# A change to a kernel

A Trainium2 kernel in raw Bass. Each change is traced through the code before it is run; then its result is given, and at the end why.

## The inputs

The reference program's inputs, by name, type and shape:

~~~text
x: float32 [64, 128, 256]
adj: float32 [128, 128]
L0_gnn_Wq: float32 [256, 256]
L0_gnn_Wk: float32 [256, 256]
L0_gnn_Wv: float32 [256, 256]
L1_gnn_w_qkv: float32 [256, 768]
L1_gnn_w_proj: float32 [256, 256]
L1_gnn_b_proj: float32 [256]
L1_gnn_ln_gamma: float32 [256]
L1_gnn_ln_beta: float32 [256]
~~~

## The kernel

This version passes the check below.

~~~python
import concourse.bass as bass
from concourse import mybir
from contextlib import ExitStack
def gnn_two_layer_kernel(nc, x, adj, wq0, wk0, wv0, w_qkv, w_proj, b_proj, gamma, beta, out):
    fp32 = mybir.dt.float32
    f32r = mybir.dt.float32r
    ALU = mybir.AluOpType
    ACT = mybir.ActivationFunctionType
    BATCH, N, D = x.shape
    H = 8
    HD = D // H
    S = 2
    C = D // 128
    R = 128 // HD
    J = S * C
    PAIRS = BATCH // S
    HALF = C * S * N // 2
    EPS = 1e-5
    SCALE = float(HD) ** -0.5
    MASKED = 1e30
    LOOP_FROM, LOOP_TO = 6, PAIRS - 2
    x_pairs = x.rearrange("(p s) n d -> p n s d", s=S)
    out_pairs = out.rearrange("(p s) n d -> p n s d", s=S)
    ctx = ExitStack()
    with ctx:
        def sb(name, shape, dt=fp32):
            return ctx.enter_context(nc.sbuf_tensor(name, shape, dt))
        def sem(name):
            return ctx.enter_context(nc.semaphore(name))
        wq0_sb = sb("wq0_sb", [128, C, D])
        wk0_sb = sb("wk0_sb", [128, C, D])
        wv0_sb = sb("wv0_sb", [128, C, D])
        wqkv_sb = sb("wqkv_sb", [128, C, 3 * D])
        wproj_sb = sb("wproj_sb", [128, C, D])
        adj_sb = sb("adj_sb", [N, N])
        bias_bc = sb("bias_bc", [128, D])
        bias2 = sb("bias2", [128, S, D])
        gamma_bc = sb("gamma_bc", [128, D])
        beta_bc = sb("beta_bc", [128, D])
        beta2 = sb("beta2", [128, S, D])
        ident = sb("ident", [128, 128])
        mask_sb = sb("mask_sb", [N, N])
        eps_c = sb("eps_c", [128, S])
        mhalf_c = sb("mhalf_c", [128, S])
        m_hi = sb("m_hi", [128, C, D], f32r)
        m_lo = sb("m_lo", [128, C, D], f32r)
        wu_hi = sb("wu_hi", [128, C, S, D + N], f32r)
        wu_lo = sb("wu_lo", [128, C, S, D + N], f32r)
        wqk_hi = sb("wqk_hi", [128, C, 2 * D], f32r)
        wqk_lo = sb("wqk_lo", [128, C, 2 * D], f32r)
        wv1_hi = sb("wv1_hi", [128, C, D], f32r)
        wv1_lo = sb("wv1_lo", [128, C, D], f32r)
        wp_hi = sb("wp_hi", [128, C, D], f32r)
        wp_lo = sb("wp_lo", [128, C, D], f32r)
        x_sb = [sb(f"x_sb{b}", [N, S, D]) for b in range(2)]
        xT_hi = sb("xT_hi", [128, C, S, N], f32r)
        xT_lo = sb("xT_lo", [128, C, S, N], f32r)
        v0_sb = sb("v0_sb", [N, S, D])
        relm = sb("relm", [N, S, N])
        sq_junk = sb("sq_junk", [N, S, N])
        ssq = sb("ssq", [N, S])
        rnorm = sb("rnorm", [N, S])
        y0 = sb("y0", [N, S, D])
        st0 = sb("st0", [N, S, 6])
        mv0 = sb("mv0", [N, S, 2])
        ve0 = sb("ve0", [N, S])
        rstd0 = sb("rstd0", [N, S])
        x1 = [sb(f"x1_{b}", [N, S, D]) for b in range(2)]
        x1b = [sb(f"x1b_{b}", [N, S, D]) for b in range(2)]
        x1T_hi = sb("x1T_hi", [128, C, S, N], f32r)
        x1T_lo = sb("x1T_lo", [128, C, S, N], f32r)
        qT = sb("qT", [128, C, S, N])
        kT = sb("kT", [128, C, S, N])
        v1 = [sb(f"v1_{b}", [N, S, D]) for b in range(2)]
        nmax = sb("nmax", [N, R, J])
        rsum = sb("rsum", [N, R, J])
        rinv = sb("rinv", [N, R, J])
        prob = [sb(f"prob{b}", [N, R, J, N]) for b in range(2)]
        pT = sb("pT", [N, R, J, N])
        oT_hi = sb("oT_hi", [128, S, C, N], f32r)
        oT_lo = sb("oT_lo", [128, S, C, N], f32r)
        o_sb = sb("o_sb", [N, S, D])
        ores = sb("ores", [N, S, D])
        og = sb("og", [N, S, D])
        y1 = sb("y1", [N, S, D])
        st1 = sb("st1", [N, S, 6])
        mv1 = sb("mv1", [N, S, 2])
        ve1 = sb("ve1", [N, S])
        rstd1 = sb("rstd1", [N, S])
        st2 = sb("st2", [N, S, 6])
        mv2 = sb("mv2", [N, S, 2])
        ve2 = sb("ve2", [N, S])
        rstd2 = sb("rstd2", [N, S])
        x2 = [sb(f"x2_{b}", [N, S, D]) for b in range(2)]
        score = [ctx.enter_context(nc.psum_tensor(f"score{r}", [128, J, N], fp32)) for r in range(R)]
        work = [ctx.enter_context(nc.psum_tensor(f"work{b}", [128, 512], fp32)) for b in range(4)]
        vr_bank, v1_bank, rt_bank = [work[0], work[1]], work[2], work[3]
        o0_bank, xT_bank, pT_bank = work[0], work[1], [work[2], work[3], work[1], work[0]]
        u_bank, ot_bank, x1T_bank, pr_bank = work[2], work[3], work[0], work[1]
        q_bank, k_bank = work[3], work[2]
        weights_loaded = sem("weights_loaded")
        ident_zeroed = sem("ident_zeroed")
        ident_ready = sem("ident_ready")
        pool_consts = sem("pool_consts")
        m_made = sem("m_made")
        wvT_made = sem("wvT_made")
        setup_step = sem("setup_step")
        setup_done = sem("setup_done")
        x_loaded = [sem(f"x_loaded{b}") for b in range(2)]
        x2_stored = [sem(f"x2_stored{b}") for b in range(2)]
        xT_made = sem("xT_made")
        u_made = sem("u_made")
        vr_made = [sem(f"vr_made{s}") for s in range(S)]
        rel_made = sem("rel_made")
        o0_made = sem("o0_made")
        x1T_made = sem("x1T_made")
        q_made = sem("q_made")
        k_made = sem("k_made")
        v1_made = sem("v1_made")
        scores_made = sem("scores_made")
        pT_made = [sem(f"pT_made{r}") for r in range(R)]
        oT_made = sem("oT_made")
        pr_made = sem("pr_made")
        xT_hi_done = sem("xT_hi_done")
        u_hi_done = sem("u_hi_done")
        v0_done = [sem(f"v0_done{s}") for s in range(S)]
        ssq_done = sem("ssq_done")
        x1T_hi_done = sem("x1T_hi_done")
        q_done = sem("q_done")
        k_done = sem("k_done")
        v1_done = sem("v1_done")
        exp_done = [sem(f"exp_done{r}") for r in range(R)]
        pT_done = [sem(f"pT_done{r}") for r in range(R)]
        oT_hi_done = sem("oT_hi_done")
        xT_lo_done = sem("xT_lo_done")
        u_lo_done = sem("u_lo_done")
        relm_done = [sem(f"relm_done{s}") for s in range(S)]
        y0_done = sem("y0_done")
        st0_done = sem("st0_done")
        mv0_done = sem("mv0_done")
        x1_done = sem("x1_done")
        x1T_lo_done = sem("x1T_lo_done")
        max_done = [sem(f"max_done{r}") for r in range(R)]
        rinv_done = [sem(f"rinv_done{r}") for r in range(R)]
        oT_lo_done = sem("oT_lo_done")
        o_done = sem("o_done")
        st1_done = sem("st1_done")
        mv1_done = sem("mv1_done")
        og_done = sem("og_done")
        y1_done = sem("y1_done")
        st2_done = sem("st2_done")
        mv2_done = sem("mv2_done")
        x2_done = sem("x2_done")
        rnorm_done = sem("rnorm_done")
        ve0_done = sem("ve0_done")
        rstd0_done = sem("rstd0_done")
        x1b_done = sem("x1b_done")
        prob_done = [sem(f"prob_done{r}") for r in range(R)]
        ores_done = sem("ores_done")
        ve1_done = sem("ve1_done")
        rstd1_done = sem("rstd1_done")
        ve2_done = sem("ve2_done")
        rstd2_done = sem("rstd2_done")
        def wait(eng, semaphore, count):
            if not (isinstance(count, int) and count <= 0):
                eng.wait_ge(semaphore, count)
        def counts(eng, t):
            kept = {}
            def count(c):
                if isinstance(t, int):
                    return min(t + c, PAIRS)
                if c not in kept:
                    kept[c] = eng.snap(t + c)
                return kept[c]
            return count
        def dma_count(eng, t, c, b):
            if isinstance(t, int):
                return 8 * (t + c - b) + 16
            return eng.snap(8 * t + (8 * (c - b) + 16))
        def run_steps(eng, step):
            for t in range(LOOP_FROM):
                step(t, t % 2)
            with eng.Fori(LOOP_FROM, LOOP_TO - 1, 2) as t:
                step(t, 0)
                step(t + 1, 1)
            for t in range(LOOP_TO, PAIRS + 3):
                step(t, t % 2)
        def present(t, c):
            return not isinstance(t, int) or 0 <= t + c < PAIRS
        block = ctx.enter_context(nc.Block())
        @block.sync
        def _(sp):
            for dst, src in ((adj_sb, adj),
                             (wq0_sb, wq0.rearrange("(c p) n -> p c n", p=128)),
                             (wk0_sb, wk0.rearrange("(c p) n -> p c n", p=128)),
                             (wv0_sb, wv0.rearrange("(c p) n -> p c n", p=128)),
                             (wqkv_sb, w_qkv.rearrange("(c p) n -> p c n", p=128)),
                             (wproj_sb, w_proj.rearrange("(c p) n -> p c n", p=128)),
                             (bias_bc, b_proj.rearrange("(a n) -> a n", a=1).to_broadcast([128, D])),
                             (gamma_bc, gamma.rearrange("(a n) -> a n", a=1).to_broadcast([128, D])),
                             (beta_bc, beta.rearrange("(a n) -> a n", a=1).to_broadcast([128, D]))):
                sp.dma_start(dst[:], src).then_inc(weights_loaded, 16)
            for b in range(2):
                sp.dma_start(x_sb[b][:], x_pairs[b]).then_inc(x_loaded[b], 16)
            def step(t, b):
                count = counts(sp, t)
                if present(t, 2):
                    wait(sp, y0_done, count(1))
                    sp.dma_start(x_sb[b][:], x_pairs[t + 2]).then_inc(x_loaded[b], 16)
                if present(t, -3):
                    wait(sp, x2_done, count(-2))
                    sp.dma_start(out_pairs[t - 3], x2[1 - b][:]).then_inc(x2_stored[1 - b], 16)
            run_steps(sp, step)
            for b in range(2):
                sp.wait_ge(x2_stored[b], 16 * PAIRS // 2)
        @block.gpsimd
        def _(pool):
            nc.gpsimd.memset(ident[:], 0.0).then_inc(ident_zeroed, 1)
            nc.gpsimd.memset(eps_c[:], EPS).then_inc(pool_consts, 1)
            nc.gpsimd.memset(mhalf_c[:], -0.5).then_inc(pool_consts, 1)
            pool.wait_ge(ident_zeroed, 1)
            nc.gpsimd.affine_select(out=ident[:], in_=ident[:], compare_op=ALU.not_equal, fill=1.0, base=0,
                                    pattern=[[-1, 128]], channel_multiplier=1).then_inc(ident_ready, 1)
            pool.wait_ge(pool_consts, 2)
            pool.wait_ge(setup_done, 1)
            def inv_sqrt(mv, ve, ve_done, rstd, rstd_done, mv_ready, value):
                wait(pool, mv_ready, value)
                nc.gpsimd.tensor_tensor(ve[:], mv[:, :, 1], eps_c[:], ALU.add).then_inc(ve_done, 1)
                wait(pool, ve_done, value)
                nc.gpsimd.tensor_tensor(rstd[:], ve[:], mhalf_c[:], ALU.pow).then_inc(rstd_done, 1)
            def step(t, b):
                count = counts(pool, t)
                A, B, CC = present(t, 0), present(t, -1), present(t, -2)
                def normalise(r, c):
                    p = prob[(1 - b) if c == 0 else b]
                    wait(pool, rinv_done[r], count(c))
                    nc.gpsimd.tensor_tensor(p[:, r], p[:, r], rinv[:, r].unsqueeze(2).to_broadcast([N, J, N]),
                                            ALU.mult).then_inc(prob_done[r], 1)
                if CC:
                    normalise(R - 1, -1)
                if A:
                    wait(pool, ssq_done, count(1))
                    nc.gpsimd.tensor_tensor(rnorm[:], ssq[:], mhalf_c[:], ALU.pow).then_inc(rnorm_done, 1)
                if present(t, -3):
                    inv_sqrt(mv2, ve2, ve2_done, rstd2, rstd2_done, mv2_done, count(-2))
                if A:
                    inv_sqrt(mv0, ve0, ve0_done, rstd0, rstd0_done, mv0_done, count(1))
                if B:
                    wait(pool, x1_done, count(0))
                    wait(pool, ores_done, count(-2))
                    nc.gpsimd.tensor_tensor(x1b[1 - b][:], x1[1 - b][:], beta2[:], ALU.add).then_inc(x1b_done, 1)
                if B:
                    normalise(0, 0)
                    normalise(1, 0)
                if CC:
                    wait(pool, o_done, count(-1))
                    nc.gpsimd.tensor_tensor(ores[:], o_sb[:], x1b[b][:], ALU.add).then_inc(ores_done, 1)
                    inv_sqrt(mv1, ve1, ve1_done, rstd1, rstd1_done, mv1_done, count(-1))
                if B:
                    normalise(2, 0)
            run_steps(pool, step)
        @block.scalar
        def _(act):
            act.wait_ge(setup_done, 1)
            def copy_xT(count):
                wait(act, xT_made, count(2))
                nc.scalar.copy(xT_hi[:].rearrange("p c s n -> p (c s n)"), xT_bank[:]).then_inc(xT_hi_done, 1)
            def copy_u(count):
                wait(act, u_made, count(2))
                nc.scalar.copy(wu_hi[:, :, :, D:D + N],
                               u_bank[:].rearrange("p (c s n) -> p c s n", c=C, s=S)).then_inc(u_hi_done, 1)
            def step(t, b):
                count = counts(act, t)
                A, B, CC, NEXT = present(t, 0), present(t, -1), present(t, -2), present(t, 1)
                def copy_v0(s):
                    wait(act, relm_done[s], count(1))
                    wait(act, o0_made, count(0))
                    nc.scalar.copy(v0_sb[:, s], vr_bank[s][:, 0:D]).then_inc(v0_done[s], 1)
                def copy_pT(r):
                    wait(act, pT_made[r], count(-1))
                    wait(act, oT_made, count(-2))
                    nc.scalar.copy(pT[:, r].rearrange("p j n -> p (j n)"), pT_bank[r][:]).then_inc(pT_done[r], 1)
                def exps(r):
                    wait(act, max_done[r], count(0))
                    wait(act, pT_made[r], count(-2))
                    for j in range(J):
                        last = nc.scalar.activation(prob[1 - b][:, r, j], score[r][:, j], ACT.Exp,
                                                    bias=nmax[:, r, j:j + 1], scale=-1.0,
                                                    accum_out=rsum[:, r, j:j + 1])
                    last.then_inc(exp_done[r], 1)
                if A:
                    copy_v0(0)
                    copy_v0(1)
                if B:
                    wait(act, v1_made, count(0))
                    wait(act, oT_made, count(-2))
                    nc.scalar.copy(v1[1 - b][:].rearrange("p s n -> p (s n)"), v1_bank[:]).then_inc(v1_done, 1)
                if A:
                    wait(act, rel_made, count(1))
                    for s in range(S):
                        last = nc.scalar.activation(sq_junk[:, s], rt_bank[:, s * N:(s + 1) * N], ACT.Square,
                                                    accum_out=ssq[:, s:s + 1])
                    last.then_inc(ssq_done, 1)
                if NEXT:
                    copy_xT(count)
                if CC:
                    for r in range(R):
                        copy_pT(r)
                if B:
                    exps(0)
                if CC:
                    wait(act, oT_made, count(-1))
                    wait(act, pr_made, count(-2))
                    nc.scalar.copy(oT_hi[:].rearrange("p s c n -> p (s c n)"), ot_bank[:]).then_inc(oT_hi_done, 1)
                if NEXT:
                    copy_u(count)
                if A:
                    wait(act, x1T_made, count(1))
                    nc.scalar.copy(x1T_hi[:].rearrange("p c s n -> p (c s n)"), x1T_bank[:]).then_inc(x1T_hi_done, 1)
                if B:
                    exps(1)
                    exps(2)
                if A:
                    wait(act, q_made, count(1))
                    nc.scalar.copy(qT[:].rearrange("p c s n -> p (c s n)"), q_bank[:]).then_inc(q_done, 1)
                if B:
                    exps(3)
                if A:
                    wait(act, k_made, count(1))
                    nc.scalar.copy(kT[:].rearrange("p c s n -> p (c s n)"), k_bank[:]).then_inc(k_done, 1)
            copy_xT(lambda c: 1)
            copy_u(lambda c: 1)
            run_steps(act, step)
        @block.vector
        def _(dve):
            steps = [0]
            def in_turn(instruction):
                steps[0] += 1
                instruction.then_inc(setup_step, 1)
                dve.wait_ge(setup_step, steps[0])
            def split(hi, lo, full):
                in_turn(nc.vector.tensor_copy(hi, full))
                in_turn(nc.vector.tensor_tensor(lo, full, hi.bitcast(fp32), ALU.subtract))
            dve.wait_ge(weights_loaded, 9 * 16)
            dve.wait_ge(ident_ready, 1)
            nc.vector.tensor_scalar(mask_sb[:], adj_sb[:], 0.0, MASKED, ALU.is_equal, ALU.mult)
            nc.vector.tensor_copy(bias2[:], bias_bc[:].unsqueeze(1).to_broadcast([128, S, D]))
            nc.vector.tensor_copy(beta2[:], beta_bc[:].unsqueeze(1).to_broadcast([128, S, D]))
            in_turn(nc.vector.tensor_scalar(wqkv_sb[:, :, 0:D], wqkv_sb[:, :, 0:D], -SCALE, None, ALU.mult))
            split(wqk_hi[:], wqk_lo[:], wqkv_sb[:, :, 0:2 * D])
            split(wv1_hi[:], wv1_lo[:], wqkv_sb[:, :, 2 * D:3 * D])
            split(wp_hi[:], wp_lo[:], wproj_sb[:])
            dve.wait_ge(m_made, 1)
            split(m_hi[:], m_lo[:], work[0][:].rearrange("p (c n) -> p c n", c=C))
            dve.wait_ge(wvT_made, 1)
            for s in range(S):
                split(wu_hi[:, :, s, 0:D], wu_lo[:, :, s, 0:D], work[1][:].rearrange("p (c n) -> p c n", c=C))
            nc.vector.memset(st0[:], 0.0).then_inc(setup_done, 1)
            def split_xT(value):
                wait(dve, xT_hi_done, value)
                nc.vector.tensor_tensor(xT_lo[:].rearrange("p c s n -> p (c s n)"), xT_bank[:],
                                        xT_hi[:].bitcast(fp32).rearrange("p c s n -> p (c s n)"),
                                        ALU.subtract).then_inc(xT_lo_done, 1)
            def split_u(value):
                wait(dve, u_hi_done, value)
                nc.vector.tensor_tensor(wu_lo[:, :, :, D:D + N],
                                        u_bank[:].rearrange("p (c s n) -> p c s n", c=C, s=S),
                                        wu_hi[:, :, :, D:D + N].bitcast(fp32), ALU.subtract).then_inc(u_lo_done, 1)
            split_xT(1)
            split_u(1)
            def step(t, b):
                count = counts(dve, t)
                def norm_stats(y, st, mv, st_done, mv_done, value):
                    for s in range(S):
                        last = nc.vector.bn_stats(st[:, s], y[:, s])
                    last.then_inc(st_done, 1)
                    dve.wait_ge(setup_done, 1)
                    wait(dve, st_done, value)
                    for s in range(S):
                        last = nc.vector.bn_aggr(mv[:, s], st[:, s])
                    last.then_inc(mv_done, 1)
                def maxes(r):
                    dve.wait_ge(setup_done, 1)
                    if r == 0:
                        wait(dve, scores_made, count(0))
                    for j in range(J):
                        last = nc.vector.tensor_tensor_reduce(out=score[r][:, j], in0=score[r][:, j], in1=mask_sb[:],
                                                              scale=1.0, scalar=3e38, op0=ALU.add, op1=ALU.min,
                                                              accum_out=nmax[:, r, j:j + 1])
                    last.then_inc(max_done[r], 1)
                def inverses(r, c):
                    wait(dve, exp_done[r], count(c))
                    wait(dve, prob_done[r], count(c - 1))
                    nc.vector.reciprocal(rinv[:, r], rsum[:, r]).then_inc(rinv_done[r], 1)
                def mask_rel(s):
                    wait(dve, vr_made[s], count(1))
                    nc.vector.tensor_tensor(relm[:, s], vr_bank[s][:, D:D + N], adj_sb[:],
                                            ALU.mult).then_inc(relm_done[s], 1)
                A, B, CC, NEXT = present(t, 0), present(t, -1), present(t, -2), present(t, 1)
                LAST = present(t, -3)
                if A:
                    mask_rel(0)
                    mask_rel(1)
                if CC:
                    inverses(R - 1, -1)
                if LAST:
                    wait(dve, og_done, count(-2))
                    wait(dve, rstd1_done, count(-2))
                    wait(dve, ores_done, count(-2))
                    for s in range(S):
                        last = nc.vector.scalar_tensor_tensor(y1[:, s], og[:, s], rstd1[:, s:s + 1], ores[:, s],
                                                              ALU.mult, ALU.add)
                    last.then_inc(y1_done, 1)
                    wait(dve, y1_done, count(-2))
                    norm_stats(y1, st2, mv2, st2_done, mv2_done, count(-2))
                if B:
                    maxes(0)
                if NEXT:
                    split_xT(count(2))
                if A:
                    wait(dve, o0_made, count(1))
                    wait(dve, rnorm_done, count(1))
                    for s in range(S):
                        last = nc.vector.scalar_tensor_tensor(y0[:, s], o0_bank[:, s * D:(s + 1) * D], rnorm[:, s:s + 1],
                                                              x_sb[b][:, s], ALU.mult, ALU.add)
                    last.then_inc(y0_done, 1)
                    wait(dve, y0_done, count(1))
                    norm_stats(y0, st0, mv0, st0_done, mv0_done, count(1))
                if B:
                    maxes(1)
                if A:
                    wait(dve, rstd0_done, count(1))
                    wait(dve, x1b_done, count(-1))
                    for s in range(S):
                        last = nc.vector.tensor_scalar(x1[b][:, s], y0[:, s], mv0[:, s, 0:1], rstd0[:, s:s + 1],
                                                       ALU.subtract, ALU.mult)
                    last.then_inc(x1_done, 1)
                if LAST:
                    wait(dve, rstd2_done, count(-2))
                    wait(dve, x2_stored[1 - b], dma_count(dve, t, -5, 1 - b))
                    for s in range(S):
                        last = nc.vector.tensor_scalar(x2[1 - b][:, s], y1[:, s], mv2[:, s, 0:1], rstd2[:, s:s + 1],
                                                       ALU.subtract, ALU.mult)
                    last.then_inc(x2_done, 1)
                if CC:
                    wait(dve, oT_hi_done, count(-1))
                    nc.vector.tensor_tensor(oT_lo[:].rearrange("p s c n -> p (s c n)"), ot_bank[:],
                                            oT_hi[:].bitcast(fp32).rearrange("p s c n -> p (s c n)"),
                                            ALU.subtract).then_inc(oT_lo_done, 1)
                if B:
                    inverses(0, 0)
                    maxes(2)
                if A:
                    wait(dve, x1T_hi_done, count(1))
                    nc.vector.tensor_tensor(x1T_lo[:].rearrange("p c s n -> p (c s n)"), x1T_bank[:],
                                            x1T_hi[:].bitcast(fp32).rearrange("p c s n -> p (c s n)"),
                                            ALU.subtract).then_inc(x1T_lo_done, 1)
                if NEXT:
                    split_u(count(2))
                if B:
                    maxes(3)
                    inverses(1, 0)
                if CC:
                    wait(dve, pr_made, count(-1))
                    wait(dve, ores_done, count(-2))
                    nc.vector.tensor_tensor(o_sb[:].rearrange("p s n -> p (s n)"), pr_bank[:],
                                            bias2[:].rearrange("p s n -> p (s n)"), ALU.add).then_inc(o_done, 1)
                    wait(dve, o_done, count(-1))
                    norm_stats(o_sb, st1, mv1, st1_done, mv1_done, count(-1))
                    wait(dve, mv1_done, count(-1))
                    for s in range(S):
                        last = nc.vector.scalar_tensor_tensor(og[:, s], o_sb[:, s], mv1[:, s, 0:1], gamma_bc[:],
                                                              ALU.subtract, ALU.mult)
                    last.then_inc(og_done, 1)
                if B:
                    inverses(2, 0)
            run_steps(dve, step)
        @block.tensor
        def _(pe):
            pe.wait_ge(weights_loaded, 9 * 16)
            pe.wait_ge(ident_ready, 1)
            for a in range(C):
                for e in range(C):
                    last = nc.tensor.matmul(work[0][:, a * D:(a + 1) * D], wq0_sb[:, e, a * 128:(a + 1) * 128],
                                            wk0_sb[:, e, :], start=(e == 0), stop=(e == C - 1))
            last.then_inc(m_made, 1)
            for c in range(C):
                for e in range(C):
                    last = nc.tensor.transpose(work[1][:, c * D + e * 128:c * D + (e + 1) * 128],
                                               wv0_sb[:, e, c * 128:(c + 1) * 128], ident[:])
            last.then_inc(wvT_made, 1)
            pe.wait_ge(setup_done, 1)
            def matmul_split(bank, passes, before_last=None):
                for n, (l, r) in enumerate(passes):
                    if n == 2 and before_last is not None:
                        before_last()
                    for c in range(C):
                        last = nc.tensor.matmul(bank, l(c), r(c), start=(n == 0 and c == 0),
                                                stop=(n == 2 and c == C - 1))
                return last
            def weights_times(bank, w_hi, w_lo, at, a_hi, a_lo, before_last=None):
                def weights(w):
                    return lambda c: w[:, c, at:at + 128]
                def tokens(a):
                    return lambda c: a[:, c].rearrange("p s n -> p (s n)")
                return matmul_split(bank, [(weights(w_hi), tokens(a_hi)), (weights(w_lo), tokens(a_hi)),
                                           (weights(w_hi), tokens(a_lo))], before_last)
            def transpose_x(src, bank, made):
                for c in range(C):
                    for s in range(S):
                        last = nc.tensor.transpose(bank[:, (c * S + s) * N:(c * S + s + 1) * N],
                                                   src[:, s, c * 128:(c + 1) * 128], ident[:])
                last.then_inc(made, 1)
            def project_u(u, count):
                if u == 0:
                    wait(pe, xT_hi_done, count(2))
                last = weights_times(u_bank[:, u * S * N:(u + 1) * S * N], m_hi, m_lo, u * 128, xT_hi, xT_lo,
                                     lambda: wait(pe, xT_lo_done, count(2)) if u == 0 else None)
                if u == C - 1:
                    last.then_inc(u_made, 1)
            pe.wait_ge(x_loaded[0], 16)
            transpose_x(x_sb[0], xT_bank, xT_made)
            for u in range(C):
                project_u(u, lambda c: c - 1)
            def step(t, b):
                count = counts(pe, t)
                def scores(s, c):
                    j = s * C + c
                    for r in range(R):
                        last = nc.tensor.matmul(score[r][:, j], qT[HD * r:HD * (r + 1), c, s, :],
                                                kT[HD * r:HD * (r + 1), c, s, :], start=True, stop=True)
                    return last
                def transpose_probs(r):
                    wait(pe, prob_done[r], count(-1))
                    for j in range(J):
                        last = nc.tensor.transpose(pT_bank[r][:, j * N:(j + 1) * N], prob[b][:, r, j], ident[:])
                    last.then_inc(pT_made[r], 1)
                def values1(s):
                    last = matmul_split(v1_bank[:, s * D:(s + 1) * D],
                                        [(lambda c: x1T_hi[:, c, s], lambda c: wv1_hi[:, c]),
                                         (lambda c: x1T_hi[:, c, s], lambda c: wv1_lo[:, c]),
                                         (lambda c: x1T_lo[:, c, s], lambda c: wv1_hi[:, c])])
                    if s == S - 1:
                        last.then_inc(v1_made, 1)
                def values_rel(s):
                    if s == 0:
                        wait(pe, u_hi_done, count(1))
                    else:
                        wait(pe, o_done, count(-2))
                    last = matmul_split(vr_bank[s][:, 0:D + N],
                                        [(lambda c: xT_hi[:, c, s], lambda c: wu_hi[:, c, s]),
                                         (lambda c: xT_lo[:, c, s], lambda c: wu_hi[:, c, s]),
                                         (lambda c: xT_hi[:, c, s], lambda c: wu_lo[:, c, s])],
                                        lambda: wait(pe, u_lo_done, count(1)) if s == 0 else None)
                    last.then_inc(vr_made[s], 1)
                A, B, CC, NEXT = present(t, 0), present(t, -1), present(t, -2), present(t, 1)
                if A:
                    values_rel(0)
                    values_rel(1)
                if B:
                    for r in range(R):
                        wait(pe, exp_done[r], count(-1))
                    wait(pe, q_done, count(0))
                    wait(pe, k_done, count(0))
                    scores(0, 0)
                    scores(0, 1)
                    values1(0)
                    values1(1)
                if A:
                    for s in range(S):
                        wait(pe, relm_done[s], count(1))
                        last = nc.tensor.transpose(rt_bank[:, s * N:(s + 1) * N], relm[:, s], ident[:])
                    last.then_inc(rel_made, 1)
                if B:
                    scores(1, 0)
                    scores(1, 1).then_inc(scores_made, 1)
                if NEXT:
                    wait(pe, x_loaded[1 - b], dma_count(pe, t, 1, 1 - b))
                    wait(pe, v0_done[1], count(1))
                    transpose_x(x_sb[1 - b], xT_bank, xT_made)
                if A:
                    for s in range(S):
                        wait(pe, v0_done[s], count(1))
                        last = nc.tensor.matmul(o0_bank[:, s * D:(s + 1) * D], relm[:, s], v0_sb[:, s],
                                                start=True, stop=True)
                    last.then_inc(o0_made, 1)
                if CC:
                    wait(pe, v1_done, count(0))
                    transpose_probs(0)
                    wait(pe, ssq_done, count(1))
                    transpose_probs(1)
                    wait(pe, xT_lo_done, count(2))
                    if not A:
                        wait(pe, o_done, count(-2))
                    transpose_probs(2)
                    wait(pe, y0_done, count(1))
                    transpose_probs(3)
                if NEXT:
                    if CC:
                        wait(pe, pT_done[0], count(-1))
                    elif B:
                        wait(pe, v1_done, count(0))
                    project_u(0, count)
                if CC:
                    for r in range(R):
                        wait(pe, pT_done[r], count(-1))
                    for s in range(S):
                        for c in range(C):
                            j = s * C + c
                            for r in range(R):
                                h = c * R + r
                                last = nc.tensor.matmul(ot_bank[HD * r:HD * (r + 1), j * N:(j + 1) * N],
                                                        v1[b][:, s, h * HD:(h + 1) * HD], pT[:, r, j],
                                                        start=True, stop=True)
                    last.then_inc(oT_made, 1)
                if NEXT:
                    for u in range(1, C):
                        project_u(u, count)
                if A:
                    wait(pe, x1_done, count(1))
                    transpose_x(x1[b], x1T_bank, x1T_made)
                if CC:
                    wait(pe, oT_hi_done, count(-1))
                    for s in range(S):
                        last = matmul_split(pr_bank[:, s * D:(s + 1) * D],
                                            [(lambda c: oT_hi[:, s, c], lambda c: wp_hi[:, c]),
                                             (lambda c: oT_hi[:, s, c], lambda c: wp_lo[:, c]),
                                             (lambda c: oT_lo[:, s, c], lambda c: wp_hi[:, c])],
                                            lambda: wait(pe, oT_lo_done, count(-1)) if s == 0 else None)
                    last.then_inc(pr_made, 1)
                if A:
                    wait(pe, x1T_hi_done, count(1))
                    for part, bank, made in ((0, q_bank, q_made), (1, k_bank, k_made)):
                        if part == 1:
                            wait(pe, u_lo_done, count(2))
                        for u in range(C):
                            last = weights_times(bank[:, u * S * N:(u + 1) * S * N], wqk_hi, wqk_lo,
                                                 part * D + u * 128, x1T_hi, x1T_lo,
                                                 lambda: wait(pe, x1T_lo_done, count(1)) if part + u == 0 else None)
                        last.then_inc(made, 1)
            run_steps(pe, step)
_INS = ['x', 'adj', 'L0_gnn_Wq', 'L0_gnn_Wk', 'L0_gnn_Wv', 'L1_gnn_w_qkv', 'L1_gnn_w_proj',
        'L1_gnn_b_proj', 'L1_gnn_ln_gamma', 'L1_gnn_ln_beta']
_OUTS = [((64, 128, 256), 'float32')]
def kernel(**inputs):
    import numpy as _np
    import concourse.bacc as _bacc
    from concourse import mybir as _mybir
    from concourse.bass_utils import run_bass_kernel_spmd as _run
    nc = _bacc.Bacc("TRN2", target_bir_lowering=False, num_devices=1)
    arrays, args = {}, []
    for name in _INS:
        a = _np.ascontiguousarray(inputs[name])
        arrays[f"in_{name}_dram"] = a
        args.append(nc.dram_tensor(f"in_{name}_dram", a.shape, _mybir.dt.from_np(a.dtype), kind="ExternalInput").ap())
    for i, (shape, dtype) in enumerate(_OUTS):
        dt = _mybir.dt.from_np(_np.dtype(dtype))
        args.append(nc.dram_tensor(f"out_{i}_dram", shape, dt, kind="ExternalOutput").ap())
    gnn_two_layer_kernel(nc, *args)
    r = _run(nc, [arrays], core_ids=[0])
    got = tuple(r.results[0][f"out_{i}_dram"] for i in range(len(_OUTS)))
    return got[0]
~~~

## The check

Each version is built for the chip and then run in the instruction-level simulator with its race detector on. The run must end, and the outputs must be finite and agree with the reference within bounds. A version can fail by a data race, a semaphore race, a deadlock, NaN or inf, wrong values, a read of memory that it has not written, or a refusal by the build. The simulator fills memory that was never written with NaN and refuses most reads of bytes that still belong to an earlier tile.

## Change 1, to the kernel above

~~~diff
--- before.py
+++ after.py
@@ -33,10 +33,8 @@
         wqkv_sb = sb("wqkv_sb", [128, C, 3 * D])
         wproj_sb = sb("wproj_sb", [128, C, D])
         adj_sb = sb("adj_sb", [N, N])
-        bias_bc = sb("bias_bc", [128, D])
         bias2 = sb("bias2", [128, S, D])
         gamma_bc = sb("gamma_bc", [128, D])
-        beta_bc = sb("beta_bc", [128, D])
         beta2 = sb("beta2", [128, S, D])
         ident = sb("ident", [128, 128])
         mask_sb = sb("mask_sb", [N, N])
@@ -98,14 +96,29 @@
         o0_bank, xT_bank, pT_bank = work[0], work[1], [work[2], work[3], work[1], work[0]]
         u_bank, ot_bank, x1T_bank, pr_bank = work[2], work[3], work[0], work[1]
         q_bank, k_bank = work[3], work[2]
-        weights_loaded = sem("weights_loaded")
+        wqk0_loaded = sem("wqk0_loaded")
+        wv0_loaded = sem("wv0_loaded")
+        adj_loaded = sem("adj_loaded")
+        wqkv_loaded = sem("wqkv_loaded")
+        wproj_loaded = sem("wproj_loaded")
+        vectors_loaded = sem("vectors_loaded")
         ident_zeroed = sem("ident_zeroed")
         ident_ready = sem("ident_ready")
         pool_consts = sem("pool_consts")
+        mask_made = sem("mask_made")
         m_made = sem("m_made")
+        m_hi_done = sem("m_hi_done")
+        m_lo_done = sem("m_lo_done")
         wvT_made = sem("wvT_made")
-        setup_step = sem("setup_step")
-        setup_done = sem("setup_done")
+        wvT_hi_done = sem("wvT_hi_done")
+        wvT_lo_done = sem("wvT_lo_done")
+        wq_scaled = sem("wq_scaled")
+        wqk_hi_done = sem("wqk_hi_done")
+        wqk_lo_done = sem("wqk_lo_done")
+        wv1_hi_done = sem("wv1_hi_done")
+        wv1_lo_done = sem("wv1_lo_done")
+        wp_hi_done = sem("wp_hi_done")
+        wp_lo_done = sem("wp_lo_done")
         x_loaded = [sem(f"x_loaded{b}") for b in range(2)]
         x2_stored = [sem(f"x2_stored{b}") for b in range(2)]
         xT_made = sem("xT_made")
@@ -187,21 +200,27 @@
                 step(t, t % 2)
         def present(t, c):
             return not isinstance(t, int) or 0 <= t + c < PAIRS
+        def first(t, c):
+            return isinstance(t, int) and t == c
         block = ctx.enter_context(nc.Block())
         @block.sync
         def _(sp):
-            for dst, src in ((adj_sb, adj),
-                             (wq0_sb, wq0.rearrange("(c p) n -> p c n", p=128)),
-                             (wk0_sb, wk0.rearrange("(c p) n -> p c n", p=128)),
-                             (wv0_sb, wv0.rearrange("(c p) n -> p c n", p=128)),
-                             (wqkv_sb, w_qkv.rearrange("(c p) n -> p c n", p=128)),
-                             (wproj_sb, w_proj.rearrange("(c p) n -> p c n", p=128)),
-                             (bias_bc, b_proj.rearrange("(a n) -> a n", a=1).to_broadcast([128, D])),
-                             (gamma_bc, gamma.rearrange("(a n) -> a n", a=1).to_broadcast([128, D])),
-                             (beta_bc, beta.rearrange("(a n) -> a n", a=1).to_broadcast([128, D]))):
-                sp.dma_start(dst[:], src).then_inc(weights_loaded, 16)
-            for b in range(2):
-                sp.dma_start(x_sb[b][:], x_pairs[b]).then_inc(x_loaded[b], 16)
+            def chunks(w):
+                return w.rearrange("(c p) n -> p c n", p=128)
+            def on_all_rows(v):
+                return v.rearrange("(a n) -> a n", a=1).to_broadcast([128, D])
+            sp.dma_start(wq0_sb[:], chunks(wq0)).then_inc(wqk0_loaded, 16)
+            sp.dma_start(wk0_sb[:], chunks(wk0)).then_inc(wqk0_loaded, 16)
+            sp.dma_start(x_sb[0][:], x_pairs[0]).then_inc(x_loaded[0], 16)
+            sp.dma_start(wv0_sb[:], chunks(wv0)).then_inc(wv0_loaded, 16)
+            sp.dma_start(adj_sb[:], adj).then_inc(adj_loaded, 16)
+            sp.dma_start(wqkv_sb[:], chunks(w_qkv)).then_inc(wqkv_loaded, 16)
+            sp.dma_start(x_sb[1][:], x_pairs[1]).then_inc(x_loaded[1], 16)
+            sp.dma_start(wproj_sb[:], chunks(w_proj)).then_inc(wproj_loaded, 16)
+            sp.dma_start(gamma_bc[:], on_all_rows(gamma)).then_inc(vectors_loaded, 16)
+            for s in range(S):
+                sp.dma_start(bias2[:, s], on_all_rows(b_proj)).then_inc(vectors_loaded, 16)
+                sp.dma_start(beta2[:, s], on_all_rows(beta)).then_inc(vectors_loaded, 16)
             def step(t, b):
                 count = counts(sp, t)
                 if present(t, 2):
@@ -221,8 +240,9 @@
             pool.wait_ge(ident_zeroed, 1)
             nc.gpsimd.affine_select(out=ident[:], in_=ident[:], compare_op=ALU.not_equal, fill=1.0, base=0,
                                     pattern=[[-1, 128]], channel_multiplier=1).then_inc(ident_ready, 1)
+            pool.wait_ge(wqkv_loaded, 16)
+            nc.gpsimd.tensor_scalar(wqkv_sb[:, :, 0:D], wqkv_sb[:, :, 0:D], -SCALE, None, ALU.mult).then_inc(wq_scaled, 1)
             pool.wait_ge(pool_consts, 2)
-            pool.wait_ge(setup_done, 1)
             def inv_sqrt(mv, ve, ve_done, rstd, rstd_done, mv_ready, value):
                 wait(pool, mv_ready, value)
                 nc.gpsimd.tensor_tensor(ve[:], mv[:, :, 1], eps_c[:], ALU.add).then_inc(ve_done, 1)
@@ -248,6 +268,8 @@
                 if B:
                     wait(pool, x1_done, count(0))
                     wait(pool, ores_done, count(-2))
+                    if first(t, 1):
+                        pool.wait_ge(vectors_loaded, 5 * 16)
                     nc.gpsimd.tensor_tensor(x1b[1 - b][:], x1[1 - b][:], beta2[:], ALU.add).then_inc(x1b_done, 1)
                 if B:
                     normalise(0, 0)
@@ -261,7 +283,8 @@
             run_steps(pool, step)
         @block.scalar
         def _(act):
-            act.wait_ge(setup_done, 1)
+            def split_hi(hi, full, done):
+                nc.scalar.copy(hi, full).then_inc(done, 1)
             def copy_xT(count):
                 wait(act, xT_made, count(2))
                 nc.scalar.copy(xT_hi[:].rearrange("p c s n -> p (c s n)"), xT_bank[:]).then_inc(xT_hi_done, 1)
@@ -291,6 +314,12 @@
                 if A:
                     copy_v0(0)
                     copy_v0(1)
+                    if first(t, 0):
+                        act.wait_ge(wqkv_loaded, 16)
+                        split_hi(wv1_hi[:], wqkv_sb[:, :, 2 * D:3 * D], wv1_hi_done)
+                    if first(t, 1):
+                        act.wait_ge(wproj_loaded, 16)
+                        split_hi(wp_hi[:], wproj_sb[:], wp_hi_done)
                 if B:
                     wait(act, v1_made, count(0))
                     wait(act, oT_made, count(-2))
@@ -329,33 +358,20 @@
                     wait(act, k_made, count(1))
                     nc.scalar.copy(kT[:].rearrange("p c s n -> p (c s n)"), k_bank[:]).then_inc(k_done, 1)
             copy_xT(lambda c: 1)
+            act.wait_ge(m_made, 1)
+            split_hi(m_hi[:], work[0][:].rearrange("p (c n) -> p c n", c=C), m_hi_done)
+            act.wait_ge(wvT_made, 1)
+            for s in range(S):
+                split_hi(wu_hi[:, :, s, 0:D], work[3][:].rearrange("p (c n) -> p c n", c=C), wvT_hi_done)
             copy_u(lambda c: 1)
+            act.wait_ge(wq_scaled, 1)
+            split_hi(wqk_hi[:], wqkv_sb[:, :, 0:2 * D], wqk_hi_done)
             run_steps(act, step)
         @block.vector
         def _(dve):
-            steps = [0]
-            def in_turn(instruction):
-                steps[0] += 1
-                instruction.then_inc(setup_step, 1)
-                dve.wait_ge(setup_step, steps[0])
-            def split(hi, lo, full):
-                in_turn(nc.vector.tensor_copy(hi, full))
-                in_turn(nc.vector.tensor_tensor(lo, full, hi.bitcast(fp32), ALU.subtract))
-            dve.wait_ge(weights_loaded, 9 * 16)
-            dve.wait_ge(ident_ready, 1)
-            nc.vector.tensor_scalar(mask_sb[:], adj_sb[:], 0.0, MASKED, ALU.is_equal, ALU.mult)
-            nc.vector.tensor_copy(bias2[:], bias_bc[:].unsqueeze(1).to_broadcast([128, S, D]))
-            nc.vector.tensor_copy(beta2[:], beta_bc[:].unsqueeze(1).to_broadcast([128, S, D]))
-            in_turn(nc.vector.tensor_scalar(wqkv_sb[:, :, 0:D], wqkv_sb[:, :, 0:D], -SCALE, None, ALU.mult))
-            split(wqk_hi[:], wqk_lo[:], wqkv_sb[:, :, 0:2 * D])
-            split(wv1_hi[:], wv1_lo[:], wqkv_sb[:, :, 2 * D:3 * D])
-            split(wp_hi[:], wp_lo[:], wproj_sb[:])
-            dve.wait_ge(m_made, 1)
-            split(m_hi[:], m_lo[:], work[0][:].rearrange("p (c n) -> p c n", c=C))
-            dve.wait_ge(wvT_made, 1)
-            for s in range(S):
-                split(wu_hi[:, :, s, 0:D], wu_lo[:, :, s, 0:D], work[1][:].rearrange("p (c n) -> p c n", c=C))
-            nc.vector.memset(st0[:], 0.0).then_inc(setup_done, 1)
+            def split_lo(lo, full, hi, hi_done, done, value=1):
+                dve.wait_ge(hi_done, value)
+                nc.vector.tensor_tensor(lo, full, hi.bitcast(fp32), ALU.subtract).then_inc(done, 1)
             def split_xT(value):
                 wait(dve, xT_hi_done, value)
                 nc.vector.tensor_tensor(xT_lo[:].rearrange("p c s n -> p (c s n)"), xT_bank[:],
@@ -367,6 +383,12 @@
                                         u_bank[:].rearrange("p (c s n) -> p c s n", c=C, s=S),
                                         wu_hi[:, :, :, D:D + N].bitcast(fp32), ALU.subtract).then_inc(u_lo_done, 1)
             split_xT(1)
+            split_lo(m_lo[:], work[0][:].rearrange("p (c n) -> p c n", c=C), m_hi[:], m_hi_done, m_lo_done)
+            for s in range(S):
+                split_lo(wu_lo[:, :, s, 0:D], work[3][:].rearrange("p (c n) -> p c n", c=C), wu_hi[:, :, s, 0:D],
+                         wvT_hi_done, wvT_lo_done, S)
+            dve.wait_ge(adj_loaded, 16)
+            nc.vector.tensor_scalar(mask_sb[:], adj_sb[:], 0.0, MASKED, ALU.is_equal, ALU.mult).then_inc(mask_made, 1)
             split_u(1)
             def step(t, b):
                 count = counts(dve, t)
@@ -374,13 +396,13 @@
                     for s in range(S):
                         last = nc.vector.bn_stats(st[:, s], y[:, s])
                     last.then_inc(st_done, 1)
-                    dve.wait_ge(setup_done, 1)
+                    dve.wait_ge(mask_made, 1)
                     wait(dve, st_done, value)
                     for s in range(S):
                         last = nc.vector.bn_aggr(mv[:, s], st[:, s])
                     last.then_inc(mv_done, 1)
                 def maxes(r):
-                    dve.wait_ge(setup_done, 1)
+                    dve.wait_ge(mask_made, 1)
                     if r == 0:
                         wait(dve, scores_made, count(0))
                     for j in range(J):
@@ -401,6 +423,10 @@
                 if A:
                     mask_rel(0)
                     mask_rel(1)
+                    if first(t, 0):
+                        split_lo(wqk_lo[:], wqkv_sb[:, :, 0:2 * D], wqk_hi[:], wqk_hi_done, wqk_lo_done)
+                    if first(t, 1):
+                        split_lo(wp_lo[:], wproj_sb[:], wp_hi[:], wp_hi_done, wp_lo_done)
                 if CC:
                     inverses(R - 1, -1)
                 if LAST:
@@ -460,7 +486,11 @@
                 if B:
                     maxes(3)
                     inverses(1, 0)
-                if CC:
+                if first(t, 0):
+                    split_lo(wv1_lo[:], wqkv_sb[:, :, 2 * D:3 * D], wv1_hi[:], wv1_hi_done, wv1_lo_done)
+                if CC:
+                    if first(t, 2):
+                        dve.wait_ge(vectors_loaded, 5 * 16)
                     wait(dve, pr_made, count(-1))
                     wait(dve, ores_done, count(-2))
                     nc.vector.tensor_tensor(o_sb[:].rearrange("p s n -> p (s n)"), pr_bank[:],
@@ -477,19 +507,6 @@
             run_steps(dve, step)
         @block.tensor
         def _(pe):
-            pe.wait_ge(weights_loaded, 9 * 16)
-            pe.wait_ge(ident_ready, 1)
-            for a in range(C):
-                for e in range(C):
-                    last = nc.tensor.matmul(work[0][:, a * D:(a + 1) * D], wq0_sb[:, e, a * 128:(a + 1) * 128],
-                                            wk0_sb[:, e, :], start=(e == 0), stop=(e == C - 1))
-            last.then_inc(m_made, 1)
-            for c in range(C):
-                for e in range(C):
-                    last = nc.tensor.transpose(work[1][:, c * D + e * 128:c * D + (e + 1) * 128],
-                                               wv0_sb[:, e, c * 128:(c + 1) * 128], ident[:])
-            last.then_inc(wvT_made, 1)
-            pe.wait_ge(setup_done, 1)
             def matmul_split(bank, passes, before_last=None):
                 for n, (l, r) in enumerate(passes):
                     if n == 2 and before_last is not None:
@@ -518,10 +535,25 @@
                                      lambda: wait(pe, xT_lo_done, count(2)) if u == 0 else None)
                 if u == C - 1:
                     last.then_inc(u_made, 1)
+            pe.wait_ge(wqk0_loaded, 2 * 16)
+            for a in range(C):
+                for e in range(C):
+                    last = nc.tensor.matmul(work[0][:, a * D:(a + 1) * D], wq0_sb[:, e, a * 128:(a + 1) * 128],
+                                            wk0_sb[:, e, :], start=(e == 0), stop=(e == C - 1))
+            last.then_inc(m_made, 1)
+            pe.wait_ge(ident_ready, 1)
             pe.wait_ge(x_loaded[0], 16)
             transpose_x(x_sb[0], xT_bank, xT_made)
+            pe.wait_ge(wv0_loaded, 16)
+            for c in range(C):
+                for e in range(C):
+                    last = nc.tensor.transpose(work[3][:, c * D + e * 128:c * D + (e + 1) * 128],
+                                               wv0_sb[:, e, c * 128:(c + 1) * 128], ident[:])
+            last.then_inc(wvT_made, 1)
+            pe.wait_ge(m_lo_done, 1)
             for u in range(C):
                 project_u(u, lambda c: c - 1)
+            pe.wait_ge(wvT_lo_done, S)
             def step(t, b):
                 count = counts(pe, t)
                 def scores(s, c):
@@ -564,6 +596,8 @@
                     wait(pe, k_done, count(0))
                     scores(0, 0)
                     scores(0, 1)
+                    if first(t, 1):
+                        pe.wait_ge(wv1_lo_done, 1)
                     values1(0)
                     values1(1)
                 if A:
@@ -621,6 +655,8 @@
                     transpose_x(x1[b], x1T_bank, x1T_made)
                 if CC:
                     wait(pe, oT_hi_done, count(-1))
+                    if first(t, 2):
+                        pe.wait_ge(wp_lo_done, 1)
                     for s in range(S):
                         last = matmul_split(pr_bank[:, s * D:(s + 1) * D],
                                             [(lambda c: oT_hi[:, s, c], lambda c: wp_hi[:, c]),
@@ -630,6 +666,8 @@
                     last.then_inc(pr_made, 1)
                 if A:
                     wait(pe, x1T_hi_done, count(1))
+                    if first(t, 0):
+                        pe.wait_ge(wqk_lo_done, 1)
                     for part, bank, made in ((0, q_bank, q_made), (1, k_bank, k_made)):
                         if part == 1:
                             wait(pe, u_lo_done, count(2))
~~~

### Trace

1. The diff, in order.
   - SBUF: `bias_bc` and `beta_bc` go.
   - Semaphores: `weights_loaded`, `setup_step`, `setup_done` go; 18 come: six load semaphores, `mask_made`, and pairs for m, wvT, wqk, wv1, wp plus `wq_scaled`.
   - `first(t, c)` is added.
   - SP: loads reordered; bias2 and beta2 are filled by DMA, two halves each.
   - Pool: scales `wqkv_sb[:, :, 0:D]`; waits for the vectors at t=1.
   - ACT: makes every hi half: m and wvT (now work[3]) and wqk before the steps, wv1 at t=0, wp at t=1.
   - DVE: makes the lo halves; mask moves; the st0 memset goes; `setup_done` becomes `mask_made`; vectors wait at t=2.
   - PE: set-up moves after the helpers, wvT goes to work[3]; new waits at t=0, 1, 2.

2. Load counts. `wqk0_loaded` gets 2 increments of 16 and PE waits for 32. `vectors_loaded` gets 1 + 2 + 2 = 5 and both waiters ask for `5 * 16` = 80. The others get one and are awaited at 16. The Trainium skill's DMA page says an intermediate value does not tell which bytes have landed; every wait here asks for the full total, so sharing is harmless.

3. Who writes bias2, beta2 and gamma_bc before use? Pool reads beta2 first at t=1 (B first true there), after `pool.wait_ge(vectors_loaded, 5 * 16)`. DVE reads bias2 at t=2, the first CC, under its own wait; gamma_bc is read later in that same block. bias2[:, 0] and [:, 1] are both filled, for all 128 rows.

4. PE set-up. It waits for wq0 and wk0 and writes m to work[0]. `ident_ready` comes before the first transpose, and `x_loaded[0]` before x is read. x goes to work[1], then wvT to work[3] after `wv0_loaded`. `pe.wait_ge(m_lo_done, 1)` stands before project_u, which writes u to work[2].

5. Does any bank meet two engines in set-up? ACT reads work[1] after `xT_made`, work[0] after `m_made`, work[3] after `wvT_made`, work[2] after `u_made`. DVE reads work[1] after `xT_hi_done`, work[0] after `m_hi_done`, work[3] after `wvT_hi_done` reaches S=2, work[2] after `u_hi_done`. The first DVE split_lo of wvT asks for 2, so ACT has finished both of its reads of work[3]. Each bank passes PE, ACT, DVE in turn.

6. When does PE write those banks again? In step 0, values_rel(0) writes work[0]: PE has waited for `m_lo_done`. values_rel(1) writes work[1]; its `wait(pe, o_done, count(-2))` is skipped, but project_u waited for `xT_lo_done` at 1. relm transposes write work[3], after `pe.wait_ge(wvT_lo_done, S)`. project_u writes work[2] after `u_lo_done` at 1, and k after `u_lo_done` at 2. Closed for all four.

7. values_rel operands at t=0. wu_hi columns 0:D: `wvT_lo_done` = 2 implies both ACT writes. wu_lo 0:D: the same. Columns D:D+N: `u_hi_done` 1, then `u_lo_done` 1 before the third pass. DVE may still be writing wu_lo D:D+N during pass two? Passes are hi·hi, xT_lo·wu_hi, then xT_hi·wu_lo after `before_last`; wu_lo is touched only in the third. For s=1 the PE queue has already passed that wait.

8. Pool's scaling. `pool.wait_ge(wqkv_loaded, 16)` precedes the in-place multiply on columns 0:D, SBUF only, so the rule against GpSimd in PSUM is respected; fp32 single-input with an immediate is the same call form DVE used. ACT reads 0:2D only after `wq_scaled`. DVE reads 0:2D after `wqk_hi_done`, hence after Pool. ACT's read of 2D:3D at t=0 follows its own `wq_scaled` wait and is disjoint anyway. Columns D:2D and 2D:3D are DMA data that Pool had already seen landed.

9. First uses of the split weights. wqk: PE at t=0 waits `wqk_lo_done`, set by DVE after mask_rel at t=0. wv1: hi by ACT at t=0, lo by DVE late in t=0, PE waits at t=1 before values1. wp: hi by ACT at t=1, lo by DVE after mask_rel at t=1, PE waits at t=2 before its first pr matmul. Each lo completion implies its hi. `first` is false for loop registers, and the loop starts at 6, so each runs once.

10. Can these waits close a cycle? Set-up: PE m, x, wvT need only loads and ident. ACT copies xT, m, wvT; DVE follows with xT_lo, m_lo, wvT_lo. PE then makes u, ACT copy_u, DVE split_u. `wq_scaled` rests only on Pool and a load. Step 0: DVE mask_rel needs vr_made, then wqk_lo needs wqk_hi, made by ACT before its steps. ACT copy_v0 needs both relm, already signalled; wv1_hi follows. DVE's wv1_lo comes after split_u(2), which needs PE's second u; that does not rest on wv1_lo. Step 1: DVE's wp_lo waits for ACT's wp_hi, which follows copy_v0 with relm_done 2 (given) and `o0_made` 1 (step 0). PE at t=1 needs wv1_lo from the end of DVE's t=0, whose remaining needs are met by PE's t=0. No edge runs back.

11. What did the removed waits carry? DVE's adj_sb for mask_rel: now `dve.wait_ge(adj_loaded, 16)` before split_u. The mask read in maxes waits on `mask_made`, which covers the same-engine read after write that the skill's Vector page warns of. Without the memset, is st0 read unwritten? bn_stats writes st0 whole per s, then `st_done` is awaited before bn_aggr. Pool's mhalf_c and eps_c rest on `pool_consts` 2. DVE reads x_sb[b] for y0 after `o0_made`, behind PE's x_loaded wait.

12. Legality. ACT may read PSUM and write SBUF; copies into f32r match copy_xT. DVE's subtracts take at most one PSUM input; wqk and wp take two SBUF inputs, both from partition 0. Each m and wvT matmul group stays within 256 columns, one bank; groups in one bank run one after another. Net 15 semaphores on 86 stays below the 256 on the core, of which some are reserved. SBUF shrinks.

13. Weighing: no fault found. The riskiest new access is the wvT bank in work[3], reused by rt at t=0, closed by `pe.wait_ge(wvT_lo_done, S)`; next is Pool's scaling, closed by `act.wait_ge(wq_scaled, 1)`. The forecast is a pass, with the residual doubt on the builder's view of the Pool tensor_scalar.

Verdict before the run: it passes the check (chance of passing: 88 in 100).

### Result

The version passed the check.

## Why change 1 passed

A near version failed with a data race:

~~~text
PsumBankConflict: PSUM bank conflict (core 0): DVE READ(work3) and the earlier Activation READ(work3) both use PSUM bank 7, partitions 0-31, and nothing orders them: the earlier instruction is Activation instruction #4 and engine DVE is only synchronized with Activation instructions through #3.
Prior Instruction I-442 : ACT TensorCopy out=[dt.float32r@wu_hi_set+384:[[1536, 128], [768, 2], [1, 256]]] in=[dt.float32@work3_set:[[512, 128], [1, 512]]]  update:S[wvT_hi_done]++1
[cut]
~~~

From that version to this one:

~~~diff
--- before.py
+++ after.py
@@ -387,5 +387,5 @@
             for s in range(S):
                 split_lo(wu_lo[:, :, s, 0:D], work[3][:].rearrange("p (c n) -> p c n", c=C), wu_hi[:, :, s, 0:D],
-                         wvT_hi_done, wvT_lo_done, s + 1)
+                         wvT_hi_done, wvT_lo_done, S)
             dve.wait_ge(adj_loaded, 16)
             nc.vector.tensor_scalar(mask_sb[:], adj_sb[:], 0.0, MASKED, ALU.is_equal, ALU.mult).then_inc(mask_made, 1)
~~~

The weakest place is the PSUM bank `work[3]` in set-up. ACT reads the whole bank twice, once per `s`, through `split_hi(wu_hi[:, :, s, 0:D], work[3][:]...`, and DVE reads it twice for the lo halves. Nothing orders ACT against DVE there except `wvT_hi_done`.

The near version passed `s + 1`, so DVE's first subtract started after one increment. That covered its data dependency, since `wu_hi` for `s` = 0 was complete, but ACT's second copy could still be reading the bank. The message shows this. I-442 writes `wu_hi_set+384`, the `s` = 1 half (rows of D + N = 384). It is Activation instruction #4 after the copies of xT, m and `s` = 0, and DVE is synchronised only through #3.

In this version `wvT_hi_done, wvT_lo_done, S` makes both DVE reads wait for 2, so both ACT reads have completed. PE reuses the bank for the `relm` transposes only after `pe.wait_ge(wvT_lo_done, S)`.

The deciding rule is in the message and in the Trainium skill's PSUM page: two engines on one bank and quadrant conflict even when both only read, and the page reports the error for ScalarE read against VectorE read. The other banks pass PE, ACT, DVE in turn by their own semaphores. The passing run covers the simulator only; a chip run is not run.

The trace in hindsight. Step 5 decided it: it saw that the first `split_lo` asks for 2, "so ACT has finished both of its reads of work[3]". That is exactly what the near version lacked. Step 6 supplied the later reuse under `wvT_lo_done`. Step 13 named the bank's reuse by the `relm` transposes as the riskiest access, with Pool's scaling next; the near run shows the ACT and DVE pair of step 5 to be at least as fragile. The result settles the open doubt of step 13: the build accepted Pool's `tensor_scalar`.

To carry over. When one engine makes several copies from a PSUM bank and another engine then reads that bank, check that the second engine's wait counts every copy from the bank, not only the copy whose output it consumes, because reads by two engines also conflict.
